# A change to a kernel

A Trainium2 kernel in raw Bass. Each change is traced through the code before it is run; then its result is given, and at the end why.

## The inputs

The reference program's inputs, by name, type and shape:

~~~text
L0_attn_h: float32 [8, 512, 256]
L0_attn_W0: float32 [256, 768]
L0_attn_W1: float32 [256, 768]
L0_ffn_centroids: float32 [8, 256]
L0_ffn_gamma: float32 [8, 256]
L0_ffn_beta: float32 [8, 256]
L0_ffn_W1: float32 [8, 1024, 256]
L0_ffn_b1: float32 [8, 1024]
L0_ffn_W2: float32 [8, 256, 1024]
L0_ffn_b2: float32 [8, 256]
L1_attn_xw: float32 [256]
L1_attn_rW: float32 [256, 256]
L1_attn_kW: float32 [256, 256]
L1_attn_vW: float32 [256, 256]
L1_attn_gW: float32 [256, 256]
L1_attn_r_la: float32 [64, 256]
L1_attn_r_lb: float32 [256, 64]
L1_attn_r_ll: float32 [256]
L1_attn_k_la: float32 [64, 256]
L1_attn_k_lb: float32 [256, 64]
L1_attn_k_ll: float32 [256]
L1_attn_v_la: float32 [64, 256]
L1_attn_v_lb: float32 [256, 64]
L1_attn_v_ll: float32 [256]
L1_attn_g_la: float32 [64, 256]
L1_attn_g_lb: float32 [256, 64]
L1_attn_g_ll: float32 [256]
L1_attn_d_la: float32 [64, 256]
L1_attn_d_lb: float32 [256, 64]
L1_attn_d_ll: float32 [256]
L1_attn_ln_w: float32 [16]
L1_attn_ln_b: float32 [16]
L1_attn_oW: float32 [256, 256]
L1_attn_init_state: float32 [16, 16, 16]
L1_attn_u: float32 [256]
L1_ffn_w_ln1: float32 [256]
L1_ffn_Wq: float32 [256, 1024]
L1_ffn_Wkva: float32 [256, 64]
L1_ffn_Wkvb: float32 [32, 512]
L1_ffn_Wo: float32 [1024, 256]
L1_ffn_w_ln2: float32 [256]
L1_ffn_Wgate: float32 [256, 8]
L1_ffn_expert_bias: float32 [8]
L1_ffn_Wg: float32 [8, 256, 128]
L1_ffn_Wu: float32 [8, 256, 128]
L1_ffn_Wd: float32 [8, 128, 256]
L1_ffn_sWg: float32 [1, 256, 128]
L1_ffn_sWu: float32 [1, 256, 128]
L1_ffn_sWd: float32 [1, 128, 256]
~~~

## The kernel

This version passes the check below. Parts that the changes do not touch are left out, as marked.

~~~python
from contextlib import ExitStack
import concourse.bass as bass
import numpy as np
from concourse import mybir
F32 = mybir.dt.float32
BF16 = mybir.dt.bfloat16
I32 = mybir.dt.int32
U32 = mybir.dt.uint32
ALU = mybir.AluOpType
ACT = mybir.ActivationFunctionType
X = mybir.AxisListType.X
P = 128
B, T, D = 8, 512, 256
NT = T // P
KD = D // P
TILES = B * NT
E, F = 8, 1024
FC = F // P
ROW = D + 1
SLOTS = TILES + E - 1
# ... lines 21 to 30 left out
for _name, _n in (("ident", P), ("before", P), ("ones", P), ("iota", E), ("slot", SLOTS),
# ... lines 32 to 42 left out
def constants():
    c = np.zeros((P, NCONST), np.float32)
    def put(name, a):
        at, n = CONST[name]
        c[:, at:at + n] = a
    p = np.arange(P)
    put("ident", np.eye(P))
    put("before", p[:, None] < p[None, :])
    put("ones", 1.0)
    put("iota", np.arange(E)[None, :])
    put("slot", np.arange(SLOTS)[None, :] * P)
    red = np.zeros((P, HD // 4, 32), np.float32)
    spread = np.zeros((P, P), np.float32)
    mean = np.zeros((P, P), np.float32)
# ... lines 57 to 70 left out
    cos, sin = np.ones((P, T), np.float32), np.zeros((P, T), np.float32)
    for base in (ND, ND + 64):
        for r in range(RD):
            cos[base + r] = np.cos(ang[:, r // 2])
            sin[base + r] = np.sin(ang[:, r // 2]) * (1.0 if r % 2 else -1.0)
    put("cos", cos)
    put("sin", sin)
    return c
class Arena:
    def __init__(self, tensor, at=0):
        self.tensor, self.at = tensor, at
    def take(self, *shape):
        n = 1
        for s in shape:
            n *= s
        view = self.tensor[:, self.at:self.at + n]
        self.at += n
        assert self.at <= self.tensor.shape[1], self.at
        if len(shape) == 2:
            return view.rearrange("p (a b) -> p a b", a=shape[0])
        if len(shape) == 3:
            return view.rearrange("p (a b c) -> p a b c", a=shape[0], b=shape[1])
        return view
class Steps:
    def __init__(self, base):
        self.base, self.n = base, 0
# ... lines 97 to 108 stand in the diff
        mv = mem.take(NT, 2)
# ... lines 110 to 145 stand in the diff
        gru_sig = sem("gru_sig")
        gru_read = sem("gru_read")
        gru_step = sem("gru_step")
        gru_scan = sem("gru_scan")
        kept_h = sem("kept_h")
        h_ready = sem("h_ready")
        s_turned = sem("s_turned")
        s_out = sem("s_out")
        s_stored = sem("s_stored")
        chain = sem("chain")
        route_mm = sem("route_mm")
        route_read = sem("route_read")
        pos_done = sem("pos_done")
        alpha_done = sem("alpha_done")
# ... lines 160 to 199 stand in the diff
            def turn_in(b):
# ... lines 201 to 231 stand in the diff
                                                       h2[:, m, i * P:(i + 1) * P], ident)
                    last.then_inc(s_turned, 1)
            def ranks():
                pe.wait_ge(chain, 4)
                oh = onehot.rearrange("p t e -> p (t e)")
                for n, name in enumerate(("before", "ones")):
# ... lines 238 to 328 stand in the diff
                nc.vector.memset(var_eps, EPS)
                for i in range(NT):
                    nc.vector.bn_aggr(mv[:, i, :], stats[:, i, :]).then_inc(dve_step, 1)
                for i in range(NT):
# ... lines 333 to 380 stand in the diff
                nc.vector.tensor_reduce(top, scores, X, ALU.max).then_inc(top_done, 1)
                v.wait_ge(top_done, 1)
                nc.vector.tensor_tensor(cand, scores, top.rearrange("p (t o) -> p t o", o=1).broadcast_to([P, TILES, E]),
                                        ALU.is_ge).then_inc(chain, 1)
                v.wait_ge(chain, link.next())
                iota = const[:, CONST["iota"][0]:CONST["iota"][0] + E].rearrange("p (o e) -> p o e", o=1).broadcast_to([P, TILES, E])
                nc.vector.scalar_tensor_tensor(cand, cand, -float(E), iota, ALU.mult, ALU.add).then_inc(chain, 1)
                v.wait_ge(chain, link.next())
                nc.vector.tensor_reduce(first, cand, X, ALU.min).then_inc(chain, 1)
                v.wait_ge(chain, link.next())
                nc.vector.tensor_tensor(onehot, cand, first.rearrange("p (t o) -> p t o", o=1).broadcast_to([P, TILES, E]),
                                        ALU.is_equal).then_inc(chain, 1)
                link.next()
            def positions():
                v.wait_ge(route_mm, 1)
                rank = bank[6][:, 0:TILES * E].rearrange("p (t e) -> p t e", e=E)
                counts = bank[7][:, 0:TILES * E].rearrange("p (t e) -> p t e", e=E)
                one = const[:, CONST["ones"][0]:CONST["ones"][0] + TILES]
                for e in range(E):
                    last = nc.vector.tensor_tensor_scan(incl[:, :, e], one, counts[:, :, e], 0.0, ALU.mult, ALU.add)
                last.then_inc(chain, 1)
                v.wait_ge(chain, link.next())
                nc.vector.tensor_tensor(excl, incl, counts, ALU.subtract).then_inc(chain, 1)
                nc.vector.tensor_scalar_add(pad_i, incl[:, TILES - 1, :], float(P - 1)).then_inc(chain, 1)
                link.next()
                v.wait_ge(chain, link.next())
                nc.vector.tensor_tensor(excl, excl, rank, ALU.add).then_inc(route_read, 1)
                nc.vector.tensor_single_scalar(pad_i, pad_i, 7, ALU.arith_shift_right).then_inc(chain, 1)
                v.wait_ge(chain, link.next())
                nc.vector.tensor_scalar_mul(padded, pad_i, float(P)).then_inc(chain, 1)
                v.wait_ge(chain, link.next())
                nc.vector.tensor_tensor_scan(ends, one[:, 0:E], padded, 0.0, ALU.mult, ALU.add).then_inc(chain, 1)
                v.wait_ge(chain, link.next())
                nc.vector.tensor_tensor(starts, ends, padded, ALU.subtract).then_inc(chain, 1)
                v.wait_ge(chain, link.next())
                v.wait_ge(route_read, 1)
                nc.vector.tensor_tensor(excl, excl, starts.rearrange("p (o e) -> p o e", o=1).broadcast_to([P, TILES, E]),
                                        ALU.add).then_inc(chain, 1)
                v.wait_ge(chain, link.next())
                nc.vector.tensor_tensor(excl, excl, onehot, ALU.mult).then_inc(chain, 1)
                v.wait_ge(chain, link.next())
                nc.vector.tensor_reduce(posf, excl, X, ALU.add).then_inc(chain, 1)
                v.wait_ge(chain, link.next())
                nc.vector.memset(pos_all[:, TILES:TILES + NT], 0)
                nc.vector.tensor_copy(pos_all[:, 0:TILES], posf).then_inc(pos_done, 1)
                slot = const[:, CONST["slot"][0]:CONST["slot"][0] + SLOTS].rearrange("p (t o) -> p t o", o=1).broadcast_to([P, SLOTS, E])
                nc.vector.tensor_tensor(slot_ge, slot, ends.rearrange("p (o e) -> p o e", o=1).broadcast_to([P, SLOTS, E]),
                                        ALU.is_ge).then_inc(chain, 1)
                v.wait_ge(chain, link.next())
                nc.vector.tensor_reduce(slot_e, slot_ge, X, ALU.add).then_inc(chain, 1)
                v.wait_ge(chain, link.next())
# ... lines 432 to 455 stand in the diff
            g.wait_ge(half_set, 1)
# ... lines 457 to 494 stand in the diff
        def sem(name):
            return ctx.enter_context(nc.semaphore("b_" + name))
        xs = [mem.take(ROW) for _ in range(RING)]
        n_tok = mem.take(D)
        stats, mv = mem.take(6), mem.take(2)
        var_eps, rstd, neg_half = mem.take(1), mem.take(1), mem.take(1)
        nT = [mem.take(KD, P) for _ in range(2)]
        z_sb = mem.take(F)
        hT = mem.take(FC, P)
        f_sb = [mem.take(D) for _ in range(2)]
        g_sb = [mem.take(D) for _ in range(RING)]
        gamma, beta = mem.take(E * KD), mem.take(E * KD)
        b1 = mem.take(E * FC)
        b2 = mem.take(E * D)
        turn_bank, z_bank, zT_bank, out_bank = bank[0], bank[1:3], bank[3:5], bank[5:7]
        small_in = sem("small_in")
        xs_in = [sem(f"xs_in{u}") for u in range(RING)]
        var_done = sem("var_done")
        stat_step = sem("stat_step")
        rstd_done = sem("rstd_done")
        n_done = sem("n_done")
        n_turned = sem("n_turned")
        nT_done = sem("nT_done")
# ... lines 518 to 531 left out
        def tiles(engine, tile):
            with engine.Fori(0, ROUNDS) as j:
# ... lines 534 to 537 left out
        def expert_of(engine, k):
            return engine.value_load(tile_expert[0:1, bass.ds(k, 1)], min_val=0, max_val=E - 1)
        @block.sync
        def _(sp):
            for dst, name in ((gamma, "gammaT"), (beta, "betaT"), (b1, "b1T")):
                sp.dma_start(dst, io[name][:, :]).then_inc(small_in, 16)
            sp.dma_start(b2[0:1, :], io["b2row"][:, :]).then_inc(small_in, 16)
            for k in range(RING):
                sp.dma_start(xs[k], dram["sorted"][k * P:(k + 1) * P, :]).then_inc(xs_in[k], 16)
            for dst, src in loads:
                sp.dma_start(dst, src).then_inc(weights_in, 16)
            def store(k, u):
                sp.wait_ge(g_done, k + 1 + 2)
                sp.dma_start(dram["g"][bass.ds(k * P, P), :], g_sb[u]).then_inc(g_stored[u], 16)
            with sp.Fori(0, ROUNDS) as j:
                for u in range(RING):
                    k = RING * j + u
                    store(k, u)
                    sp.dma_start(xs[u], dram["sorted"][bass.ds((k + RING) * P, P), :]).then_inc(xs_in[u], 16)
            for u in range(REST):
                store(RING * ROUNDS + u, u)
# ... lines 559 to 562 left out
        def _(pe):
            ident = const[:, 0:P]
            ones_row = const[0:1, CONST["ones"][0]:CONST["ones"][0] + P]
            def turn_norm(k):
                pe.wait_ge(n_done, k + 1)
                if not (isinstance(k, int) and k == 0):
                    pe.wait_ge(nT_done, k)
                for c in range(KD):
                    last = nc.tensor.transpose(turn_bank[:, c * P:(c + 1) * P], n_tok[:, c * P:(c + 1) * P], ident)
                last.then_inc(n_turned, 1)
            def expand(k, u):
                e = expert_of(pe, k)
                pe.wait_ge(nT_done, k + 1)
                for half in range(2):
                    for c in range(KD):
                        last = nc.tensor.matmul(z_bank[half][:, :], nT[u % 2][:, c, :],
                                                w1s[:, bass.ds(e * (KD * F) + (c * F + half * 512), 512)],
# ... lines 580 to 598 left out
            pe.wait_ge(ffn_loaded, 16 * 2 * E)
# ... lines 600 to 612 left out
        def _(act):
            act.sem_inc(g_done, 2)
            for u in range(RING):
                act.sem_inc(g_stored[u], 16)
            def z_out(k):
                act.wait_ge(z_mm, k + 1)
                nc.scalar.activation(z_sb[:, 0:512], z_bank[0][:, :], ACT.Copy).then_inc(z_left, 1)
# ... lines 620 to 639 left out
        def _(v):
            v.sem_inc(f_done, 2)
            v.wait_ge(small_in, 64)
            def norm(k, u):
                step = Steps(2 * k)
                v.wait_ge(xs_in[u % RING], 4 * k - (4 * (u % RING) - 16))
                nc.vector.bn_stats(stats, xs[u % RING][:, 0:D]).then_inc(stat_step, 1)
                v.wait_ge(stat_step, step.next())
                nc.vector.memset(var_eps, EPS)
                nc.vector.bn_aggr(mv, stats).then_inc(stat_step, 1)
                v.wait_ge(stat_step, step.next())
                nc.vector.tensor_scalar_add(var_eps, mv[:, 1:2], EPS).then_inc(var_done, 1)
                v.wait_ge(rstd_done, k + 1)
                nc.vector.tensor_scalar(n_tok, xs[u % RING][:, 0:D], mv[:, 0:1], rstd, ALU.subtract, ALU.mult).then_inc(n_done, 1)
# ... lines 654 to 670 left out
            def finish(k, u):
                v.wait_ge(out_mm, k + 1)
                v.wait_ge(g_done, k + 1)
                nc.vector.scalar_tensor_tensor(f_sb[u % 2], out_bank[u % 2][:, 0:D], xs[u][:, D:D + 1], xs[u][:, 0:D],
                                               ALU.mult, ALU.add).then_inc(f_done, 1)
# ... lines 676 to 691 left out
        def _(g):
            g.memset(neg_half, -0.5).then_inc(n_set := sem("neg_set"), 1)
            g.wait_ge(n_set, 1)
            with g.Fori(0, SLOTS) as k:
                g.wait_ge(var_done, k + 1)
                nc.gpsimd.tensor_tensor(rstd, var_eps, neg_half, ALU.pow).then_inc(rstd_done, 1)
PAIR = {"r": (0, 0), "k": (0, 64), "v": (1, 0), "g": (1, 64), "d": (2, 0), "w": (2, 64)}
MIX_ORDER = "drkvg"
# ... lines 700 to 709 left out
COPIES = 4
# ... lines 711 to 717 left out
    steps, at = [[]], 0
# ... lines 719 to 728 left out
        self.at = {name: n for n, (name, _) in enumerate(table)}
# ... lines 730 to 732 left out
        self.order = {who: [x for x, w in table if w == who] for who in "avh"}
# ... lines 734 to 771 left out
    for dst, name in ([(w["la_w"], "laT"), (w["kva_w"], "kva2"), (w["q_w"], "L1_ffn_Wq"), (w["o_w"], "oWT"),
                       (w["gate_w"], "L1_ffn_Wgate")] + [(w["rkvg_w"][x], x + "WT") for x in "rkvg"]):
        loads.append((dst, io[name].rearrange("(k p) n -> p k n", p=P)))
    return w, loads
def phase_c(nc, io, dram, mem, const, psum, bank, pos_all, second, second_loads, weights_in, out):
    with ExitStack() as ctx:
        def sem(name):
            return ctx.enter_context(nc.semaphore("c_" + name))
# ... lines 780 to 790 left out
        at = 0
# ... lines 792 to 800 left out
        x2, xn = mem.take(NT, D), mem.take(NT, D)
# ... lines 802 to 818 left out
        stats, mv = mem.take(NT, 6), mem.take(NT, 2)
        var_eps, rstd, ssq, rms = mem.take(NT), mem.take(NT), mem.take(NT), mem.take(NT)
# ... lines 821 to 831 left out
        x_in, s_in, g_in = early.take(NT, D), early.take(NT, D), early.take(NT, D)
# ... lines 833 to 847 left out
        xn_turned, xnT_left, xnT_right = sem("xn_turned"), sem("xnT_left"), sem("xnT_right")
        x2_kept = sem("x2_kept")
        copy_in = [sem(f"copy_in{i}") for i in range(COPIES)]
# ... lines 851 to 858 left out
        xn_done, ssq_done, ms_done, rms_done, xb_done = (sem(x) for x in ("xn_done", "ssq_done", "ms_done", "rms_done", "xb_done"))
# ... lines 860 to 869 left out
        (s_mm, s_max, s_exp, s_inv, inv_wide, s_turn, s_keep, kv_done, scan_done, prod_done, red_mm, y_read, pv_mm, inv_mm, y_raw,
         y_out) = (sem(x) for x in ("score_mm", "max", "exp", "rowinv", "inv_wide", "turn", "keep", "kv", "scan", "prod",
# ... lines 872 to 881 left out
        def _(sp):
            def load(dst, src):
                sp.dma_start(dst, src).then_inc(weights_in, 16)
            sp.dma_start(x_in, io["L0_attn_h"][0].rearrange("(i p) d -> p i d", p=P)).then_inc(x_loaded, 16)
            sp.dma_start(s_in, dram["s"][0:T, :].rearrange("(i p) d -> p i d", p=P)).then_inc(x_loaded, 16)
# ... lines 887 to 890 left out
            def load_sequence(b):
                sp.dma_start(x_in, x_rows[bass.ds(b * T, T), :].rearrange("(i p) d -> p i d", p=P)).then_inc(x_loaded, 16)
                sp.dma_start(s_in, dram["s"][bass.ds(b * T, T), :].rearrange("(i p) d -> p i d", p=P)).then_inc(x_loaded, 16)
            def store_sequence(b):
                sp.wait_ge(out_ready, b + 1 + 1)
                sp.dma_start(out_rows[bass.ds(b * T, T), :].rearrange("(i p) d -> p i d", p=P), acc).then_inc(stored, 16)
# ... lines 897 to 901 left out
            def copy_value(b, n):
                m, at = n // HD, rho(0, n % HD)
                sp.wait_ge(kv_done, UNITS * b + n + 1)
                sp.dma_start(copies[n % COPIES],
                             dram["v"][m, at:at + HG, :].unsqueeze(0).broadcast_to([HD, HG, T])
                             ).then_inc(copy_in[n % COPIES], 16)
# ... lines 908 to 911 left out
            def sequence(b, last):
                for m in range(KD):
                    sp.wait_ge(a_read, pre.read(b, f"pr_v{m}"))
                    sp.dma_start(dram["v"][m], proj["v"][:, m, :]).then_inc(v_out, 16)
                for n in range(STATES - 1):
                    first_column(b, n)
                sp.wait_ge(v_out, 16 * KD * b + 16 * KD)
                first_column(b, STATES - 1)
                for n in range(UNITS):
                    copy_value(b, n)
                    if n > STATES:
                        first_column(b, n - 1)
                    if n == EARLY + COPIES and not last:
                        sp.wait_ge(pv_mm, GROUPS * b + 2 * GROUPS)
                        load_sequence(b + 1)
                first_column(b, UNITS - 1)
                store_sequence(b)
# ... lines 929 to 934 left out
        def _(pe):
            ident = const[:, 0:P]
# ... lines 937 to 942 left out
            def product(b, name, pairs, rows=slice(0, P)):
                begin(b, name, pre, pre_read)
                dst = bank[pre.bank(name)]
# ... lines 946 to 948 left out
            def turn(dst, src, name, b, table, sems, signal):
# ... lines 950 to 957 left out
            def project(b, x):
                src = mix[MIX_ORDER.index(x) % 2]
# ... lines 960 to 974 left out
            def scores(b, i):
# ... lines 976 to 1029 left out
            def turn_head(b):
                pe.wait_ge(xn_done, b + 1)
                for k, name in enumerate((last_g, last_u)):
                    for i in range(NT):
                        last = nc.tensor.transpose(bank[post.bank(name)][:, i * P:(i + 1) * P], xn[:, i, k * P:(k + 1) * P], ident)
                    last.then_inc(xn_turned, 1)
# ... lines 1036 to 1049 left out
            def before_attention(b, ended):
                pe.wait_ge(lerp_done, b + 1)
                for name, at, n in (("rk", 0, 2), ("vg", 2, 2), ("d", 4, 1)):
                    product(b, "la_" + name, [(la_w[:, k, at * LORA:(at + n) * LORA], lerp[:, k, :]) for k in range(KD)],
                            rows=slice(0, n * LORA))
                    pe.wait_ge(v_read2, len(post.order["v"]) * b + 1)
# ... lines 1056 to 1096 left out
            def attention(b, final):
# ... lines 1098 to 1106 left out
                def wo(half, odd, groups):
                    dst = bank[post.bank(f"wo{half}")]
# ... lines 1109 to 1174 left out
            pe.wait_ge(weights_in, 16 * NW)
# ... lines 1176 to 1183 left out
            pe.sem_inc(pv_mm, GROUPS)
# ... lines 1185 to 1192 left out
        def _(act):
            def square_head(b):
                act.wait_ge(xn_done, b + 1)
# ... lines 1196 to 1198 left out
            def right_head(b):
                act.wait_ge(xn_turned, 2 * b + 2)
                nc.scalar.activation(xnT[:, 1, :], bank[post.bank(last_u)][:, :], ACT.Copy).then_inc(xnT_right, 1)
            square_head(0)
            right_head(0)
            act.sem_inc(a_read, 1)
            act.sem_inc(a_read2, 1)
            act.sem_inc(stored, 16)
            act.wait_ge(weights_in, 16 * NW)
            q_by_head = q_w.rearrange("p k (h c) -> p k h c", c=64)
            for k in range(KD):
                nc.scalar.activation(q_by_head[:, k, :, ND:64], q_by_head[:, k, :, ND:64], ACT.Copy, scale=0.125).then_inc(q_folded, 1)
# ... lines 1211 to 1217 left out
            def take(b, name, dst, func, **kw):
                act.wait_ge(made, pre.made(b, name))
                rows = slice(LORA, 2 * LORA) if name == "la_dd" else slice(0, dst.shape[0])
                return nc.scalar.activation(dst, bank[pre.bank(name)][rows, :], func, **kw)
# ... lines 1222 to 1227 left out
            def before_attention(b):
# ... lines 1229 to 1233 left out
                for x in "rkv":
                    for m in range(KD):
                        take(b, f"pr_{x}{m}", proj[x][:, m, :], ACT.Copy).then_inc(a_read, 1)
                    if x == "v":
                        for m in range(KD):
                            take(b, f"lb_w{m}", proj["w"][:, m, :], ACT.Exp, bias=VEC["ll_w"][:, m:m + 1]).then_inc(a_read, 1)
                            act.wait_ge(a_read, pre.read(b, f"lb_w{m}"))
                            nc.scalar.activation(proj["w"][:, m, :], proj["w"][:, m, :], ACT.Exp, scale=-1.0).then_inc(w_step, 1)
                act.wait_ge(out_ready, b + 1)
                for m in range(KD):
                    take(b, f"pr_g{m}", proj["g"][:, m, :], ACT.Copy).then_inc(a_read, 1)
                nc.scalar.activation(x2, s_in, ACT.Copy).then_inc(x2_kept, 1)
                take(b, "xb1", xbT[:, 1, :], ACT.Copy, scale=VEC["w_ln1"][:, 1:2]).then_inc(a_read, 1)
                act.wait_ge(made, pre.made(b, "lat"))
                nc.scalar.activation(lat_tok.rearrange("p t c -> p (t c)"), bank[pre.bank("lat")][:, 0:NT * ND], ACT.Copy).then_inc(a_read, 1)
            def attention(b, final):
# ... lines 1250 to 1257 left out
                def keep(s):
                    i, half = s // 2, s % 2
                    h, qt = 2 * (i // NT) + half, i % NT
                    act.wait_ge(s_turn, STEPS * b + (s + 1))
                    if h >= HGROUP and h % HGROUP == 0 and qt == 0:
                        act.wait_ge(pv_mm, GROUPS * b + h // HGROUP + GROUPS)
                    nc.scalar.activation(turned[h % HGROUP][:, 0:qt + 1, qt * P:(qt + 1) * P],
                                         bank[5 + half][:, 0:(qt + 1) * P].rearrange("p (k c) -> p k c", c=P),
                                         ACT.Copy).then_inc(s_keep, 1)
# ... lines 1267 to 1308 left out
        def _(v):
# ... lines 1310 to 1427 left out
            def unit(b, n):
                scan(b, n)
                if n + 1 < UNITS:
                    outer(b, n + 1)
# ... lines 1432 to 1437 left out
            def before_attention(b, ended):
# ... lines 1439 to 1462 left out
                def rotate(n):
                    name, rows = ("ckv", P) if n == 0 else (f"q{n - 1}", P)
                    dst = ckvT if n == 0 else qT[:, n - 1, :]
                    src = bank[pre.bank(name)]
# ... lines 1467 to 1489 left out
            def attention(b, final):
# ... lines 1491 to 1560 left out
                def hidden(e):
# ... lines 1562 to 1581 left out
                for e in range(ME + 1):
                    if e < ME:
                        hidden(e + 1)
                    for half, name in enumerate("ab"):
# ... lines 1586 to 1590 left out
                        for i in (2 * half, 2 * half + 1):
                            src = bank[post.bank(f"d{e}{name}")][:, (i % 2) * D:(i % 2 + 1) * D]
# ... lines 1593 to 1611 left out
        def _(g):
            g.memset(neg_half, -0.5).then_inc(pool_set, 1)
            g.wait_ge(pool_set, 1)
            def gather(b):
# ... lines 1616 to 1618 left out
                for i in range(NT):
                    g.indirect_dma_start(out=g_in[:, i, :], out_offset=None, in_=dram["g"][:, :],
                                         in_offset=bass.IndirectOffsetOnAxis(ap=idx[:, i:i + 1], axis=0)).then_inc(g_loaded, 16)
# ... lines 1622 to 1626 left out
            def before_attention(b):
# ... lines 1628 to 1631 left out
                for n in range(1 + NH // 2):
                    name, rows = ("ckv", P) if n == 0 else (f"q{n - 1}", P)
                    dst = ckvT if n == 0 else qT[:, n - 1, :]
# ... lines 1635 to 1692 left out
def build(nc, io, out):
    with ExitStack() as ctx:
        def scratch(name, shape):
            return nc.dram_tensor(name, shape, F32, kind="Internal").ap()
        dram = {"sorted": scratch("sorted_rows", (6 * (B - 1) * P, ROW)),
# ... lines 1698 to 1700 left out
        arena = ctx.enter_context(nc.sbuf_tensor("arena", [P, 53200], F32))
        psum = ctx.enter_context(nc.psum_tensor("bank", [P, 8 * 512], F32))
        bank = [psum[:, i * 512:(i + 1) * 512] for i in range(8)]
        ffn_loaded = ctx.enter_context(nc.semaphore("ffn_loaded"))
        mem = Arena(arena)
        const = mem.take(NCONST_A)
        pos_all = mem.take(TILES + NT).bitcast(U32)
# ... lines 1708 to 1710 left out
        w1s = mem.take(E * KD * F)
        w2s = mem.take(E * FC * D)
        assert 6 * (B - 1) >= SLOTS + 1
        spare = Arena(arena, w_at + (E - 1) * KD * F)
# ... lines 1715 to 1719 left out
        weights_in = ctx.enter_context(nc.semaphore("weights_in"))
# ... lines 1721 to 1725 left out
def kernel(**inputs):
# ... lines 1727 to 1735 left out
    order = np.zeros(P, np.int64)
# ... lines 1737 to 1764 left out
    arrays, io = {}, {}
    for name in IN_NAMES:
        arrays["in_" + name] = np.ascontiguousarray(a[name])
        io[name] = nc.dram_tensor("in_" + name, arrays["in_" + name].shape, F32, kind="ExternalInput").ap()
# ... lines 1769 to 1772 left out
~~~

## The check

Each version is built for the chip and then run in the instruction-level simulator with its race detector on. The run must end, and the outputs must be finite and agree with the reference within bounds. A version can fail by a data race, a semaphore race, a deadlock, NaN or inf, wrong values, a read of memory that it has not written, or a refusal by the build. The simulator fills memory that was never written with NaN and refuses most reads of bytes that still belong to an earlier tile.

## Change 1, to the kernel above

~~~diff
--- before.py
+++ after.py
@@ -97,12 +97,19 @@
     def next(self):
         self.n += 1
         return self.base + self.n
+def units_in_order():
+    order = []
+    for s in range(B + 1):
+        for u in (0, 2, 1, 3):
+            b = s - u // 2
+            if 0 <= b < B:
+                order.append((b, u))
+    return order
+UNIT_AT = {bu: n for n, bu in enumerate(units_in_order())}
 def phase_a(nc, io, dram, mem, spare, const, bank, w1s, w2s, pos_all, tile_expert, ffn_loaded):
     with ExitStack() as ctx:
         def sem(name):
             return ctx.enter_context(nc.semaphore("a_" + name))
-        x_sb = mem.take(NT, D)
-        xn = x_sb
         xn_all = mem.take(TILES, ROW)
         zeros = mem.take(ROW)
         stats = mem.take(NT, 6)
@@ -110,36 +117,33 @@
         var_eps = mem.take(NT)
         rstd = mem.take(NT)
         neg_half = mem.take(NT)
-        h0 = mem.take(KD, T)
-        h1 = mem.take(KD, T)
-        h2 = spare.take(KD, T)
-        gru_w = [mem.take(KD, 3 * D) for _ in range(2)]
+        h1 = [mem.take(KD, T) for _ in range(2)]
+        h2 = mem.take(KD, T)
         cent = mem.take(KD, E)
-        sig_hidden, sig_gate = mem.take(T), mem.take(T)
-        sig = [[sig_hidden, sig_gate, mem.take(T), mem.take(T), spare.take(T)] for _ in range(2)]
-        scanned = mem.take(T)
+        sig = [[mem.take(T) for _ in range(5)] for _ in range(2)]
         s_tok = mem.take(NT, D)
         scores = mem.take(TILES, E)
         top = mem.take(TILES)
-        cand, onehot, incl, excl = (spare.take(TILES, E) for _ in range(4))
+        scratch = Arena(spare.tensor, spare.at)
+        h0 = [spare.take(KD, T) for _ in range(2)]
+        gru_w = [spare.take(KD, 3 * D), mem.take(KD, 3 * D)]
+        cand, onehot, incl, excl = (scratch.take(TILES, E) for _ in range(4))
         slot_ge = spare.take(SLOTS, E)
         first, posf = spare.take(TILES), spare.take(TILES)
         pad_i = spare.take(E).bitcast(I32)
         padded, ends, starts = spare.take(E), spare.take(E), spare.take(E)
         slot_e = spare.take(SLOTS)
         const_in = sem("const_in")
-        weights_in = sem("weights_in")
-        x_in = sem("x_in")
+        weights_in, weights1_in = sem("weights_in"), sem("weights1_in")
+        x_in = [sem(f"x_in{b}") for b in range(B)]
         zeroed = sem("zeroed")
         zeros_set = sem("zeros_set")
         half_set = sem("half_set")
         xn_done = sem("xn_done")
         dve_step = sem("dve_step")
         rstd_done = sem("rstd_done")
-        xn_kept = sem("xn_kept")
         xn_turned = sem("xn_turned")
-        h0_left = sem("h0_left")
-        h0_right = sem("h0_right")
+        h0_done = sem("h0_done")
         score_mm = sem("score_mm")
         scores_read = sem("scores_read")
         gru_mm = sem("gru_mm")
@@ -160,40 +164,41 @@
         top_done = sem("top_done")
         scattered = sem("scattered")
         NPER = 2 * NT + 1
+        ROUTED = B - 1
         block = ctx.enter_context(nc.Block())
         h_rows = io["L0_attn_h"].rearrange("b t d -> (b t) d")
+        def rows_of(b):
+            return xn_all[:, b * NT:(b + 1) * NT, 0:D]
+        def source(b, u):
+            return h0[b % 2] if u < 2 else h1[b % 2]
         @block.sync
         def _(sp):
-            sp.dma_start(x_sb, h_rows[0:T, :].rearrange("(i p) d -> p i d", p=P)).then_inc(x_in, 16)
+            def load_x(b):
+                sp.dma_start(rows_of(b), h_rows[b * T:(b + 1) * T, :].rearrange("(i p) d -> p i d", p=P)).then_inc(x_in[b], 16)
+            def expert_weights(e):
+                sp.dma_start(w1s[:, e * KD * F:(e + 1) * KD * F].rearrange("p (k f) -> p k f", k=KD),
+                             io["W1T"][e * D:(e + 1) * D, :].rearrange("(k p) f -> p k f", p=P)).then_inc(ffn_loaded, 16)
+                sp.dma_start(w2s[:, (E - 1 - e) * FC * D:(E - e) * FC * D].rearrange("p (k f) -> p k f", k=FC),
+                             io["W2T"][e * F:(e + 1) * F, :].rearrange("(k p) f -> p k f", p=P)).then_inc(ffn_loaded, 16)
+            load_x(0)
             sp.dma_start(const, io["const"][:, 0:NCONST_A]).then_inc(const_in, 16)
-            for layer in range(2):
-                sp.dma_start(gru_w[layer], io[f"L0_attn_W{layer}"].rearrange("(k p) n -> p k n", p=P)).then_inc(weights_in, 16)
+            sp.dma_start(gru_w[0], io["L0_attn_W0"].rearrange("(k p) n -> p k n", p=P)).then_inc(weights_in, 16)
             sp.dma_start(cent, io["centT"].rearrange("(k p) n -> p k n", p=P)).then_inc(weights_in, 16)
+            load_x(1)
+            sp.dma_start(gru_w[1], io["L0_attn_W1"].rearrange("(k p) n -> p k n", p=P)).then_inc(weights1_in, 16)
             sp.wait_ge(zeros_set, 1)
-            def expert_weights(e):
-                sp.dma_start(w1s[:, bass.ds(e * KD * F, KD * F)].rearrange("p (k f) -> p k f", k=KD),
-                             io["W1T"][bass.ds(e * D, D), :].rearrange("(k p) f -> p k f", p=P)).then_inc(ffn_loaded, 16)
-                sp.dma_start(w2s[:, bass.ds((E - 1) * FC * D - e * (FC * D), FC * D)].rearrange("p (k f) -> p k f", k=FC),
-                             io["W2T"][bass.ds(e * F, F), :].rearrange("(k p) f -> p k f", p=P)).then_inc(ffn_loaded, 16)
-            with sp.Fori(0, B - 1) as b:
-                sp.wait_ge(xn_kept, b + 1)
-                sp.wait_ge(xn_turned, 2 * b + 2)
-                sp.dma_start(x_sb, h_rows[bass.ds(b * T + T, T), :].rearrange("(i p) d -> p i d", p=P)).then_inc(x_in, 16)
+            for b in range(B - 1):
+                if b + 2 < B:
+                    load_x(b + 2)
+                sp.wait_ge(gru_mm, UNIT_AT[b, 0] + 1)
                 expert_weights(b)
                 for z in range(6):
-                    sp.dma_start(dram["sorted"][bass.ds((6 * b + z) * P, P), :], zeros).then_inc(zeroed, 16)
-            sp.wait_ge(h_ready, 4 * B + 2)
-            sp.wait_ge(s_turned, 2 * B)
+                    sp.dma_start(dram["sorted"][(6 * b + z) * P:(6 * b + z + 1) * P, :], zeros).then_inc(zeroed, 16)
+            sp.wait_ge(gru_mm, UNIT_AT[B - 1, 1] + 1)
+            sp.wait_ge(h_ready, UNIT_AT[B - 1, 1] + 1)
             sp.wait_ge(chain, ROUTE_STEPS)
             sp.wait_ge(pos_done, 1)
             expert_weights(B - 1)
-        def sequences(engine, body):
-            body(0)
-            with engine.Fori(1, B - 1) as b:
-                body(b)
-            body(B - 1)
-        def is_(b, n):
-            return isinstance(b, int) and b == n
         @block.tensor
         def _(pe):
             ident = const[:, 0:P]
@@ -201,31 +206,37 @@
                 pe.wait_ge(xn_done, NT * b + NT)
                 for k in range(KD):
                     for i in range(NT):
-                        last = nc.tensor.transpose(bank[6 + k][:, i * P:(i + 1) * P], xn[:, i, k * P:(k + 1) * P], ident)
+                        last = nc.tensor.transpose(bank[6 + k][:, i * P:(i + 1) * P], xn_all[:, b * NT + i, k * P:(k + 1) * P], ident)
                     last.then_inc(xn_turned, 1)
             def score(b):
-                pe.wait_ge(h0_left, b + 1)
-                pe.wait_ge(h0_right, b + 1)
+                pe.wait_ge(h0_done, KD * b + KD)
                 for i in range(NT):
                     for k in range(KD):
-                        last = nc.tensor.matmul(bank[6][:, i * E:(i + 1) * E], h0[:, k, i * P:(i + 1) * P], cent[:, k, :],
+                        last = nc.tensor.matmul(bank[6][:, i * E:(i + 1) * E], h0[b % 2][:, k, i * P:(i + 1) * P], cent[:, k, :],
                                                 start=(k == 0), stop=(k == KD - 1))
                 last.then_inc(score_mm, 1)
-            def banks_free(b, u):
-                pe.wait_ge(gru_sig, 20 * b + 5 * u + 5)
-                pe.wait_ge(gru_read, 4 * b + u + 1)
-            def gru_half(b, u, k):
-                layer, m, s = u // 2, u % 2, 3 * (u % 2)
-                src = h0 if layer == 0 else h1
-                for q in range(3):
-                    last = nc.tensor.matmul(bank[s + q][:, :], gru_w[layer][:, k, q * D + m * P:q * D + (m + 1) * P],
-                                            src[:, k, :], start=(k == 0), stop=(k == KD - 1))
-                if k == KD - 1:
-                    last.then_inc(gru_mm, 1)
+            def unit(b, u):
+                n, layer, m = UNIT_AT[b, u], u // 2, u % 2
+                if n >= 2:
+                    pe.wait_ge(gru_sig, 5 * (n - 2) + 5)
+                    pe.wait_ge(gru_read, n - 1)
+                if layer == 0:
+                    pe.wait_ge(h0_done, KD * b + KD)
+                else:
+                    pe.wait_ge(h_ready, UNIT_AT[b, 1] + 1)
+                if (b, u) == (0, 2):
+                    pe.wait_ge(weights1_in, 16)
+                for k in range(KD):
+                    for q in range(3):
+                        last = nc.tensor.matmul(bank[3 * (n % 2) + q][:, :], gru_w[layer][:, k, q * D + m * P:q * D + (m + 1) * P],
+                                                source(b, u)[:, k, :], start=(k == 0), stop=(k == KD - 1))
+                last.then_inc(gru_mm, 1)
             def turn_out(b):
-                pe.wait_ge(h_ready, 4 * b + 4 + 2)
-                pe.wait_ge(scores_read, b + 1)
+                pe.wait_ge(h_ready, UNIT_AT[b, 3] + 1)
+                pe.wait_ge(scores_read, min(b + 3, B))
                 for half in range(2):
+                    if b:
+                        pe.wait_ge(s_out, 2 * (b - 1) + half + 1)
                     for i in (2 * half, 2 * half + 1):
                         for m in range(KD):
                             last = nc.tensor.transpose(bank[6 + half][:, (i % 2) * D + m * P:(i % 2) * D + (m + 1) * P],
@@ -238,91 +249,90 @@
                     at = CONST[name][0]
                     last = nc.tensor.matmul(bank[6 + n][:, 0:TILES * E], const[:, at:at + P], oh, start=True, stop=True)
                 last.then_inc(route_mm, 1)
-            def sequence(b):
-                banks_free(b, 0)
-                if is_(b, B - 1):
+            pe.wait_ge(const_in, 16)
+            turn_in(0)
+            pe.wait_ge(weights_in, 32)
+            score(0)
+            for s in range(B + 1):
+                if s < B:
+                    unit(s, 0)
+                if s == ROUTED:
                     ranks()
-                gru_half(b, 0, 0)
-                gru_half(b, 0, 1)
-                banks_free(b, 1)
-                gru_half(b, 1, 0)
-                gru_half(b, 1, 1)
-                if not is_(b, 0):
-                    if is_(b, B - 1):
-                        pe.wait_ge(route_read, 1)
-                    else:
-                        pe.wait_ge(scores_read, b + 1)
-                    turn_out(b - 1)
-                for k in range(KD):
-                    pe.wait_ge(h_ready, 4 * b + k + 1 + 2)
-                    for u in (2, 3):
-                        if k == 0:
-                            banks_free(b, u)
-                        gru_half(b, u, k)
-                    if k == 0 and not is_(b, B - 1):
-                        pe.wait_ge(s_out, 2 * b + 2)
-                        turn_in(b + 1)
-                if not is_(b, B - 1):
-                    score(b + 1)
-            pe.wait_ge(const_in, 16)
-            pe.wait_ge(weights_in, 48)
-            turn_in(0)
-            score(0)
-            sequences(pe, sequence)
-            pe.wait_ge(s_out, 2 * B)
+                    unit(s - 1, 2)
+                    pe.wait_ge(route_read, 1)
+                    turn_out(s - 2)
+                else:
+                    if s >= 2:
+                        turn_out(s - 2)
+                    if s:
+                        unit(s - 1, 2)
+                if s < B:
+                    unit(s, 1)
+                if s + 1 < B:
+                    pe.wait_ge(scores_read, s + 1)
+                    if s >= 2:
+                        pe.wait_ge(s_out, 2 * (s - 2) + 2)
+                    turn_in(s + 1)
+                if s:
+                    unit(s - 1, 3)
+                if s + 1 < B:
+                    score(s + 1)
             turn_out(B - 1)
         @block.scalar
         def _(act):
-            act.sem_inc(gru_sig, 10)
-            act.sem_inc(s_out, 2)
-            act.sem_inc(s_stored, 16)
-            def right(b):
-                act.wait_ge(xn_turned, 2 * b + 2)
-                if not is_(b, 0):
-                    act.wait_ge(kept_h, 4 * b - 2)
-                nc.scalar.activation(h0[:, 1, :], bank[7][:, :], ACT.Copy).then_inc(h0_right, 1)
+            def copy_in(b):
+                if b >= 2:
+                    act.wait_ge(kept_h, UNIT_AT[b - 2, 1] + 1)
+                for k in range(KD):
+                    act.wait_ge(xn_turned, KD * b + k + 1)
+                    nc.scalar.activation(h0[b % 2][:, k, :], bank[6 + k][:, :], ACT.Copy).then_inc(h0_done, 1)
             def unit(b, u):
-                s = 3 * (u % 2)
-                act.wait_ge(gru_mm, 4 * b + u + 1)
-                act.wait_ge(gru_scan, 4 * b + u + 2)
-                act.wait_ge(h_ready, 4 * b + u + 1)
-                for n, (q, scale) in enumerate(((0, 1.0), (1, 1.0), (1, -1.0), (2, 1.0), (2, -1.0))):
-                    nc.scalar.activation(sig[u % 2][n], bank[s + q][:, :], ACT.Sigmoid, scale=scale).then_inc(gru_sig, 1)
+                n = UNIT_AT[b, u]
+                act.wait_ge(gru_mm, n + 1)
+                if n >= 2:
+                    act.wait_ge(h_ready, n - 1)
+                for x, (q, scale) in enumerate(((0, 1.0), (1, 1.0), (1, -1.0), (2, 1.0), (2, -1.0))):
+                    nc.scalar.activation(sig[n % 2][x], bank[3 * (n % 2) + q][:, :], ACT.Sigmoid, scale=scale).then_inc(gru_sig, 1)
             def store(b):
-                act.wait_ge(s_stored, 16 * b + 16)
+                if b:
+                    act.wait_ge(s_stored, 16 * b)
                 for half in range(2):
                     act.wait_ge(s_turned, 2 * b + half + 1)
                     nc.scalar.activation(s_tok[:, 2 * half:2 * half + 2, :],
                                          bank[6 + half][:, :].rearrange("p (i d) -> p i d", i=2), ACT.Copy).then_inc(s_out, 1)
-                act.wait_ge(s_out, 2 * b + 4)
-                act.dma_start(dram["s"][bass.ds(b * T, T), :].rearrange("(i p) d -> p i d", p=P), s_tok).then_inc(s_stored, 16)
-            def sequence(b):
-                if is_(b, B - 1):
+                act.wait_ge(s_out, 2 * b + 2)
+                act.dma_start(dram["s"][b * T:(b + 1) * T, :].rearrange("(i p) d -> p i d", p=P), s_tok).then_inc(s_stored, 16)
+            copy_in(0)
+            for s in range(B + 1):
+                if s == ROUTED:
                     act.wait_ge(top_done, 1)
                     nc.scalar.activation(xn_all[:, :, D], top, ACT.Sigmoid).then_inc(alpha_done, 1)
-                unit(b, 0)
-                unit(b, 1)
-                if not is_(b, 0):
-                    store(b - 1)
-                if not is_(b, B - 1):
-                    right(b + 1)
-                unit(b, 2)
-                unit(b, 3)
-            right(0)
-            sequences(act, sequence)
+                if s < B:
+                    unit(s, 0)
+                if s == ROUTED:
+                    unit(s - 1, 2)
+                    store(s - 2)
+                else:
+                    if s >= 2:
+                        store(s - 2)
+                    if s:
+                        unit(s - 1, 2)
+                if s < B:
+                    unit(s, 1)
+                if s + 1 < B:
+                    copy_in(s + 1)
+                if s:
+                    unit(s - 1, 3)
             store(B - 1)
-            act.wait_ge(s_stored, 16 * B + 16)
+            act.wait_ge(s_stored, 16 * B)
         @block.vector
         def _(v):
             v.memset(zeros, 0.0).then_inc(zeros_set, 1)
-            v.sem_inc(gru_read, 2)
-            v.sem_inc(gru_scan, 2)
-            v.sem_inc(h_ready, 2)
-            def norm(b):
+            def norm_stats(b):
                 step = Steps(NPER * b)
-                v.wait_ge(x_in, 16 * b + 16)
+                v.wait_ge(x_in[b], 16)
                 for i in range(NT):
-                    nc.vector.bn_stats(stats[:, i, :], x_sb[:, i, :]).then_inc(dve_step, 1)
+                    nc.vector.bn_stats(stats[:, i, :], rows_of(b)[:, i, :]).then_inc(dve_step, 1)
                 for i in range(NT):
                     got = step.next()
                 v.wait_ge(dve_step, got)
@@ -333,48 +343,42 @@
                     got = step.next()
                 v.wait_ge(dve_step, got)
                 nc.vector.tensor_scalar_add(var_eps, mv[:, :, 1], EPS).then_inc(dve_step, 1)
+            def norm_apply(b):
                 v.wait_ge(rstd_done, b + 1)
                 for i in range(NT):
-                    nc.vector.tensor_scalar(xn[:, i, :], x_sb[:, i, :], mv[:, i, 0:1], rstd[:, i:i + 1],
+                    nc.vector.tensor_scalar(rows_of(b)[:, i, :], rows_of(b)[:, i, :], mv[:, i, 0:1], rstd[:, i:i + 1],
                                             ALU.subtract, ALU.mult).then_inc(xn_done, 1)
-            def left(b):
-                v.wait_ge(xn_turned, 2 * b + 1)
-                if not is_(b, 0):
-                    v.wait_ge(kept_h, 4 * b - 2)
-                nc.vector.tensor_copy(h0[:, 0, :], bank[6][:, :]).then_inc(h0_left, 1)
             def read_scores(b):
                 v.wait_ge(score_mm, b + 1)
-                nc.vector.tensor_copy(scores.rearrange("p t e -> p (t e)")[:, bass.ds(b * NT * E, NT * E)],
+                nc.vector.tensor_copy(scores.rearrange("p t e -> p (t e)")[:, b * NT * E:(b + 1) * NT * E],
                                       bank[6][:, 0:NT * E]).then_inc(scores_read, 1)
             def unit(b, u):
-                hidden = bank[3 * (u % 2)]
-                s_hid, s_gate, s_rest, s_proj, kept = sig[u % 2]
-                at, n = 20 * b + 5 * u + 10, 4 * b + u
-                link = Steps(12 * b + 3 * u)
-                v.wait_ge(gru_sig, at + 1)
-                nc.vector.tensor_scalar_min(s_hid, s_hid, 0.5).then_inc(gru_step, 1)
-                v.wait_ge(gru_step, link.next())
-                nc.vector.scalar_tensor_tensor(s_hid, hidden[:, :], 0.0, s_hid, ALU.max, ALU.add).then_inc(gru_read, 1)
-                v.wait_ge(gru_read, n + 1 + 2)
-                v.wait_ge(gru_sig, at + 2)
+                n = UNIT_AT[b, u]
+                hidden = bank[3 * (n % 2)]
+                s_hid, s_gate, s_rest, s_proj, kept = sig[n % 2]
+                v.wait_ge(gru_sig, 5 * n + 1)
+                nc.vector.scalar_tensor_tensor(s_hid, hidden[:, :], 0.5, s_hid, ALU.add, ALU.max).then_inc(gru_read, 1)
+                v.wait_ge(gru_read, n + 1)
+                v.wait_ge(gru_sig, 5 * n + 2)
                 nc.vector.tensor_tensor(s_gate, s_hid, s_gate, ALU.mult).then_inc(gru_step, 1)
-                v.wait_ge(gru_step, link.next())
-                v.wait_ge(gru_sig, at + 3)
-                v.wait_ge(h_ready, n + 2)
-                nc.vector.tensor_tensor_scan(scanned, s_rest, s_gate, 0.0, ALU.mult, ALU.add).then_inc(gru_scan, 1)
-                v.wait_ge(gru_scan, n + 1 + 2)
-                v.wait_ge(gru_sig, at + 4)
-                nc.vector.tensor_tensor(scanned, scanned, s_proj, ALU.mult).then_inc(gru_step, 1)
-                v.wait_ge(gru_step, link.next())
-                if is_(b, B - 1):
-                    v.wait_ge(gru_sig, at + 5)
-                    if u == 1:
-                        v.wait_ge(h0_right, b + 1)
-                    src = h0 if u < 2 else h1
-                    nc.vector.tensor_tensor(kept, kept, src[:, u % 2, :], ALU.mult).then_inc(kept_h, 1)
+                v.wait_ge(gru_step, 2 * n + 1)
+                v.wait_ge(gru_sig, 5 * n + 3)
+                nc.vector.tensor_tensor_scan(s_hid, s_rest, s_gate, 0.0, ALU.mult, ALU.add).then_inc(gru_scan, 1)
+                v.wait_ge(gru_scan, n + 1)
+                v.wait_ge(gru_sig, 5 * n + 4)
+                nc.vector.tensor_tensor(s_hid, s_hid, s_proj, ALU.mult).then_inc(gru_step, 1)
+                v.wait_ge(gru_step, 2 * n + 2)
+                if n > UNIT_AT[ROUTED, 0]:
+                    v.wait_ge(gru_sig, 5 * n + 5)
+                    nc.vector.tensor_tensor(kept, kept, source(b, u)[:, u % 2, :], ALU.mult).then_inc(kept_h, 1)
                 v.wait_ge(kept_h, n + 1)
-                dst = h1 if u < 2 else h2
-                nc.vector.tensor_tensor(dst[:, u % 2, :], scanned, kept, ALU.add).then_inc(h_ready, 1)
+                if u < 2:
+                    dst = h1[b % 2]
+                else:
+                    dst = h2
+                    if b:
+                        v.wait_ge(s_turned, 2 * b)
+                nc.vector.tensor_tensor(dst[:, u % 2, :], s_hid, kept, ALU.add).then_inc(h_ready, 1)
             link = Steps(0)
             def hottest():
                 v.wait_ge(scores_read, B)
@@ -432,24 +436,28 @@
                 nc.vector.tensor_scalar_min(tile_expert, slot_e, float(E - 1)).then_inc(chain, 1)
                 v.wait_ge(chain, link.next())
                 assert link.n == ROUTE_STEPS
-            def sequence(b):
-                if is_(b, B - 1):
+            norm_stats(0)
+            norm_apply(0)
+            read_scores(0)
+            for s in range(B + 1):
+                if s == ROUTED:
                     hottest()
+                if s + 1 < B:
+                    norm_stats(s + 1)
+                if s == ROUTED:
                     positions()
-                unit(b, 0)
-                if not is_(b, B - 1):
-                    norm(b + 1)
-                unit(b, 1)
-                if not is_(b, B - 1):
-                    left(b + 1)
-                unit(b, 2)
-                unit(b, 3)
-                if not is_(b, B - 1):
-                    read_scores(b + 1)
-            norm(0)
-            left(0)
-            read_scores(0)
-            sequences(v, sequence)
+                if s < B:
+                    unit(s, 0)
+                if s + 1 < B:
+                    norm_apply(s + 1)
+                if s:
+                    unit(s - 1, 2)
+                if s < B:
+                    unit(s, 1)
+                if s:
+                    unit(s - 1, 3)
+                if s + 1 < B:
+                    read_scores(s + 1)
         @block.gpsimd
         def _(g):
             g.memset(neg_half, -0.5).then_inc(half_set, 1)
@@ -457,38 +465,31 @@
             def norm(b):
                 g.wait_ge(dve_step, NPER * b + NPER)
                 nc.gpsimd.tensor_tensor(rstd, var_eps, neg_half, ALU.pow).then_inc(rstd_done, 1)
-            def keep(b):
-                g.wait_ge(xn_done, NT * b + NT)
-                nc.gpsimd.tensor_copy(xn_all[:, bass.ds(b * NT, NT), 0:D], xn).then_inc(xn_kept, 1)
             def unit(b, u):
-                src = h0 if u < 2 else h1
-                if u >= 2:
-                    g.wait_ge(h_ready, 4 * b + u - 1 + 2)
+                n = UNIT_AT[b, u]
+                if u < 2:
+                    g.wait_ge(h0_done, KD * b + u + 1)
                 else:
-                    g.wait_ge(h0_left if u == 0 else h0_right, b + 1)
-                g.wait_ge(gru_sig, 20 * b + 5 * u + 5 + 10)
-                nc.gpsimd.tensor_tensor(sig[u % 2][4], sig[u % 2][4], src[:, u % 2, :], ALU.mult).then_inc(kept_h, 1)
-            def scatter(t0, t1):
-                for t in range(t0, t1):
-                    g.indirect_dma_start(out=dram["sorted"][:, :],
-                                         out_offset=bass.IndirectOffsetOnAxis(ap=pos_all[:, t:t + 1], axis=0),
-                                         in_=xn_all[:, t, :], in_offset=None).then_inc(scattered, 16)
-            def sequence(b):
-                if is_(b, B - 1):
-                    g.wait_ge(zeroed, 16 * 6 * (B - 1))
-                    g.wait_ge(alpha_done, 1)
-                    g.wait_ge(pos_done, 1)
-                    scatter(0, TILES)
-                else:
-                    unit(b, 0)
-                    norm(b + 1)
-                    unit(b, 1)
-                    keep(b + 1)
-                    unit(b, 2)
-                    unit(b, 3)
+                    g.wait_ge(h_ready, UNIT_AT[b, u - 2] + 1)
+                g.wait_ge(gru_sig, 5 * n + 5)
+                nc.gpsimd.tensor_tensor(sig[n % 2][4], sig[n % 2][4], source(b, u)[:, u % 2, :], ALU.mult).then_inc(kept_h, 1)
             norm(0)
-            keep(0)
-            sequences(g, sequence)
+            for s in range(ROUTED):
+                norm(s + 1)
+                unit(s, 0)
+                if s:
+                    unit(s - 1, 2)
+                unit(s, 1)
+                if s:
+                    unit(s - 1, 3)
+            unit(ROUTED, 0)
+            g.wait_ge(zeroed, 16 * 6 * (B - 1))
+            g.wait_ge(alpha_done, 1)
+            g.wait_ge(pos_done, 1)
+            for t in range(TILES):
+                g.indirect_dma_start(out=dram["sorted"][:, :],
+                                     out_offset=bass.IndirectOffsetOnAxis(ap=pos_all[:, t:t + 1], axis=0),
+                                     in_=xn_all[:, t, :], in_offset=None).then_inc(scattered, 16)
             g.wait_ge(scattered, 16 * TILES)
 def phase_b(nc, io, dram, mem, const, bank, w1s, w2s, tile_expert, ffn_loaded, loads, weights_in):
     with ExitStack() as ctx:
~~~

### Trace

1. The diff, hunk by hunk.
- `UNIT_AT`: a new global order of GRU units, used as semaphore base.
- Allocation: `x_sb` and `scanned` go; `h0`, `h1` double; `sig` becomes two full sets; `h0` and `gru_w[0]` move to `spare`; `cand..excl` overlay `h0[0]` through `scratch`.
- Semaphores: `x_in[b]`, `weights1_in`, `h0_done` are new; `xn_kept`, `h0_left`, `h0_right` go.
- SP: loads land in `xn_all`; loops are unrolled.
- PE: units interleave layers of neighbouring sequences; banks `3*(n%2)+q`, plus 6 and 7.
- ACT: `copy_in` fills both halves of `h0`; pre-increments go.
- DVE: `norm` is split, hidden formula changed, `kept` taken over for n > 26.
- Pool: `keep` goes; units 0..26, then the scatter.

2. Order. s=0 gives (0,0)=0, (0,1)=1; s=1 gives (1,0)=2, (0,2)=3, (1,1)=4, (0,3)=5. For s from 1 to 7: (s,0)=4s-2, (s-1,2)=4s-1, (s,1)=4s, (s-1,3)=4s+1. At s=7: 26, 27, 28, 29; at s=8: 30, 31. PE, ACT and DVE issue units in exactly this order, also at `ROUTED`=7. Pool issues 0..25, then `unit(ROUTED, 0)`=26. Counts `n + 1` therefore name the right unit.

3. Space. Old `mem`: 1024+8224+257+24+8+12+2048+3072+16+3072+512+1024+256+32 = 19581 floats. New: 8224+257+24+8+12+2048+1024+16+5120+1024+256+32+1536 = 19581. Growth is zero bytes.

4. Does `spare` run into expert 6's weights? It starts at w1s slot 7 (2048 floats), followed by w2s slot 0 (expert 7, 2048). Use: 2048 (`h0`) + 1536 (`gru_w[0]`) + 312 + 64 + 8 + 24 + 39 = 4031, under 4096. Expert 6's w2s is slot 1, beginning at 4096. Clear by 65 floats.

5. Is expert 7 loaded over live data? SP waits `gru_mm` 29 (last read of `gru_w[0]` and `h0[1]` by PE), `h_ready` 29 (kept products of 26 and 28 done), the whole `chain`, and `pos_done`. The removed `s_turned` wait guarded `h2`, now in `mem`. Covered.

6. Scratch overlay: 4*256 = 1024 floats, exactly `h0[0]`. Last tenant b=6: units 22 and 24, and `score(6)`. DVE at s=7 has finished units to 25, so it waited `gru_sig` (hence `gru_mm`) and `kept_h` for both; `read_scores(6)` waited `score_mm`. `hottest` writes afterwards, and sequence 7 uses `h0[1]`. No live reader remains.

7. `h0` reuse: `copy_in(b)` waits `kept_h` for (b-2,1) and `xn_turned`. `turn_in(b)` is issued on PE after units (b-2,0) and (b-2,1) and score(b-2), and the Trainium skill's tensor-engine page states that matmuls start and complete in program order. For b=2: kept_h≥2, and turn_in(2) follows units 0, 1 and score(0). Readers are done.

8. `h1[b%2]`: unit (b,0)=4b-2 overwrites data last read by (b-2,3)=4b-3, which DVE has just completed with its `kept_h` and `gru_sig` waits. `h2`: `v.wait_ge(s_turned, 2 * b)` holds until both halves of b-1 were transposed.

9. `sig` and GRU banks. ACT at n waits `h_ready` n-1, so unit n-2 is fully consumed, Pool's product included. PE at n waits `gru_sig` 5(n-2)+5 and `gru_read` n-1. DVE reads bank `3*(n%2)` only after sigmoid 0 finished (`5 * n + 1`), while ACT moves to the other two banks. No shared bank at one time.

10. Banks 6 and 7, step s=3: turn_out(1) waits scores_read 4, posted after score(3), which waited `h0_done` 8, so turn_in(3) was read from both banks; per half it waits `s_out` 1 and 2. turn_in(4) waits scores_read 4 and s_out 4. score(4) waits `h0_done` 10. At s=7, `ranks` waits chain 4, after scores_read 8; store(4) was covered by turn_in(7)'s s_out 10. turn_out(5) waits `route_read`, posted after rank and counts were read. turn_out(6): scores_read min(9,8)=8, s_out 11 and 12.

11. Can s=7 lock? PE: unit 26 needs unit 24's reads; ranks needs `hottest`; unit 27 needs unit 25; then route_read from `positions`, which needs only route_mm. DVE's unit 27 ends on s_turned 12 from turn_out(5), whose h_ready 26 is old. ACT: alpha, 26, 27, store(5), each with sources upstream. At s=8 turn_out(6) needs h_ready 30 from unit 29, and then unit 30 follows. At ordinary s, Pool's norm(s+1) needs norm_stats(s+1), which DVE issues before unit(s,0), and `load_x(s+1)` follows only gru_mm of (s-2,0). It advances throughout.

12. In-place norm: rows of `xn_all` are loaded under a per-sequence `x_in[b]`, 16 each. `norm_apply` reads and writes the same elements. `mv` and `rstd` are rewritten one step later, after xn_done has passed through PE and back. Scatter reads all rows: Pool's unit 26 waited h0_done 15, which follows turn_in(7) and xn_done 32; column D is covered by `alpha_done`. `zeroed` is 16*42 = 672, equal to the wait. Initialised and ordered.

13. `kept_h` has two producers. Pool posts 1..27; DVE waited kept_h 27 in unit 26 before posting 28. DVE's in-place product waits `gru_sig` 5n+5, which follows PE's wait on `h0_done` or `h_ready`, so its source is visible. No wait can be met by a wrong increment.

14. Values. Old: max(x,0)+min(sig,0.5). New: max(x+0.5, sig). For x≥0 the sigmoid's slope is at most 1/4, so x+0.5 wins; for x<0 sigmoid wins. Equal. One PSUM operand, legal under the Trainium skill's PSUM page. Scan output into `s_hid` follows `gru_step` 2n+1, the last read of the old value; its operands are `s_rest` and `s_gate`, separate buffers.

15. Weights: PE waits weights_in 32 over exactly two DMAs, and `weights1_in` before (0,2). `const_in` precedes the identity. No printed use of a dropped name remains; pre-increments and their offsets vanish together (`gru_sig`, `gru_read`, `gru_scan`, `h_ready`, `s_out`, `s_stored`).

16. Weighing: every suspicion closed. The riskiest new access is `cand` over `h0[0]`, closed by DVE's `kept_h`, `gru_sig` and `score_mm` waits for sequence 6; next is expert 7 over `gru_w[0]`, closed by `sp.wait_ge(gru_mm, UNIT_AT[B - 1, 1] + 1)`. The forecast is a pass, with residual doubt on the omitted lines around `spare`.

Verdict before the run: it passes the check (chance of passing: 88 in 100).

### Result

The version passed the check. It also gave the right result on a Trainium2 chip.

## Why change 1 passed

A near version failed with a semaphore race:

~~~text
SemaphoreRace: PE (I-147) waits for semaphore $102 a_weights_in >= 32, which can be met by SP (I-54) (incremented it to 16), SP (I-55) (incremented it to 32) and also by SP (I-55) (incremented it to 32), SP (I-57) (incremented it to 48): on hardware the wait may pass after either.
~~~

From that version to this one:

~~~diff
--- before.py
+++ after.py
@@ -135,5 +135,5 @@
         slot_e = spare.take(SLOTS)
         const_in = sem("const_in")
-        weights_in = sem("weights_in")
+        weights_in, weights1_in = sem("weights_in"), sem("weights1_in")
         x_in = [sem(f"x_in{b}") for b in range(B)]
         zeroed = sem("zeroed")
@@ -186,5 +186,5 @@
             sp.dma_start(cent, io["centT"].rearrange("(k p) n -> p k n", p=P)).then_inc(weights_in, 16)
             load_x(1)
-            sp.dma_start(gru_w[1], io["L0_attn_W1"].rearrange("(k p) n -> p k n", p=P)).then_inc(weights_in, 16)
+            sp.dma_start(gru_w[1], io["L0_attn_W1"].rearrange("(k p) n -> p k n", p=P)).then_inc(weights1_in, 16)
             sp.wait_ge(zeros_set, 1)
             for b in range(B - 1):
@@ -225,6 +225,6 @@
                 else:
                     pe.wait_ge(h_ready, UNIT_AT[b, 1] + 1)
-                if b == 0 and m == 0:
-                    pe.wait_ge(weights_in, 32 if layer == 0 else 48)
+                if (b, u) == (0, 2):
+                    pe.wait_ge(weights1_in, 16)
                 for k in range(KD):
                     for q in range(3):
~~~

The wait for the weights is where the near version went wrong. Three DMAs fill `gru_w[0]`, `cent` and `gru_w[1]`, and the new order lets PE start on the first two. In the near version all three raised `weights_in`, while PE waited for `32`, then `48` for layer 1. The message names that wait: 32 can be met by I-54 and I-55, or by I-55 and I-57. The issue order of the DMAs makes these likely `gru_w[0]`, `cent` and `gru_w[1]`. In the second case PE would read `gru_w[0]` before it has landed.

The passing version gives `gru_w[1]` its own `weights1_in`. Then 32 is the full total of `weights_in`, and `pe.wait_ge(weights1_in, 16)` at unit (0, 2) guards layer 1; unit (0, 3) and later ones follow it on PE. The old kernel also shared one semaphore among the three, but waited for the full 48.

The rule is in the message and in the Trainium skill's DMA page: DMAs need not complete in issue order, so an intermediate count does not tell whose data has landed. The same care appears in `x_in[b]`, one semaphore per load.

The trace in hindsight. The forecast was right. The near version's risk is closed in step 15: `weights_in` 32 "over exactly two DMAs", with `weights1_in` before (0,2). The step does not say what a third DMA on that semaphore would do. The riskiest access named in step 16, `cand` over `h0[0]`, is sound by step 6, but no near run tests it. Recounted: 19581 floats both before and after, 4031 of 4096 in `spare`, units 26 to 31, and 672 for `zeroed`. Step 4 rests on the left-out definition of `w_at`; the pass, on the chip too, settles that doubt for this build.

To carry over. When a change lets an engine start after only some of several DMAs have landed, check that each increment such a wait does not count is ordered after the wait or after the increments it counts; a DMA whose increment is ordered after neither needs a semaphore of its own.
